# A change to a kernel

A Trainium2 kernel in raw Bass. Each change is traced through the code before it is run; then its result is given, and at the end why.

## The inputs

From the reference program:

~~~python
kernel_name = 'mk_dlrm_tower_d1_rec_r8_5e5980'
~~~

The reference program's inputs, by name, type and shape:

~~~text
r_dense_features: float32 [2048, 128]
ids: int32 [2048, 26]
tbl_0: float32 [1000, 128]
tbl_1: float32 [1250, 128]
tbl_2: float32 [12500, 128]
tbl_3: float32 [125000, 128]
tbl_4: float32 [1000, 128]
tbl_5: float32 [1000, 128]
tbl_6: float32 [12500, 128]
tbl_7: float32 [1250, 128]
tbl_8: float32 [1000, 128]
tbl_9: float32 [12500, 128]
tbl_10: float32 [12500, 128]
tbl_11: float32 [12500, 128]
tbl_12: float32 [1250, 128]
tbl_13: float32 [1000, 128]
tbl_14: float32 [12500, 128]
tbl_15: float32 [1250, 128]
tbl_16: float32 [12500, 128]
tbl_17: float32 [1000, 128]
tbl_18: float32 [12500, 128]
tbl_19: float32 [1250, 128]
tbl_20: float32 [1250, 128]
tbl_21: float32 [1250, 128]
tbl_22: float32 [1250, 128]
tbl_23: float32 [1000, 128]
tbl_24: float32 [1250, 128]
tbl_25: float32 [1000, 128]
W_top1: float32 [607, 512]
b_top1: float32 [512]
W_top2: float32 [512, 256]
b_top2: float32 [256]
W_top3: float32 [256, 1]
~~~

## The kernel

This version passes the check below.

~~~python
from contextlib import ExitStack
import concourse.bass as bass
from concourse import mybir
P = 128
ALU = mybir.AluOpType
ACT = mybir.ActivationFunctionType
F32 = mybir.dt.float32
I32 = mybir.dt.int32
F16 = mybir.dt.float16
U32 = mybir.dt.uint32
F32R = mybir.dt.float32r
SPREAD = (5, 6, 9, 24, 26)
def dlrm_tower(nc, dense, ids, tables, w1, w1_laid, b1, w2, b2, w3, out):
    B, D = dense.shape
    F = len(tables)
    N = F + 1
    H1, H2 = w1.shape[1], w2.shape[1]
    M1, M2 = H1 // P, H2 // P
    L2 = M1 * M2
    PAIRS = N * (N - 1) // 2
    R = 2 * P
    ROUNDS = B // R
    assert D == P and B % (2 * R) == 0 and w1.shape[0] == 2 * D + PAIRS
    PASSES = ROUNDS // 2
    Q = 4
    QS = P // Q
    J = N - 1
    JG = -(-J // Q)
    jcount = [min(JG, J - g * JG) for g in range(Q)]
    HALF = QS // 2
    ACT_Q = 3
    NA, ND = ACT_Q * Q + 1, (Q - ACT_Q) * Q
    rest = [f for f in range(N) if f not in SPREAD]
    groups = []
    for f in rest:
        g = groups[-1] if groups else None
        if g and len(g) < 4 and (len(g) == 1 or f - g[-1] == g[1] - g[0]):
            g.append(f)
        else:
            groups.append([f])
    NG = len(groups)
    X = len(SPREAD)
    V = tables[SPREAD[0] - 1].shape[0]
    KT = 8
    KP = V // KT
    assert V == KP * KT and KP <= P and all(tables[f - 1].shape[0] == V for f in SPREAD)
    KH = KT // 2
    PLACES = 6
    EARLY = 3
    assert X <= PLACES
    at_place = {k: k for k in range(X)}
    with ExitStack() as ctx:
        def sb(name, shape, dt=F32):
            return ctx.enter_context(nc.sbuf_tensor(name, shape, dt))
        def ps(name, shape):
            return ctx.enter_context(nc.psum_tensor(name, shape, F32))
        def sem(name):
            return ctx.enter_context(nc.semaphore(name))
        ident = sb("ident", [P, P])
        ones = sb("ones", [P, P])
        idx = [sb(f"idx{v}", [P, F], I32) for v in range(4)]
        rows = [sb(f"rows{u}", [P, len(rest), D]) for u in range(2)]
        vecs = [sb(f"vecs{s}", [P, 2, P, N]) for s in range(2)]
        inter = sb("inter", [P, JG + 1, P])
        x_hi = sb("x_hi", [P, JG + 1, R], F32R)
        x_lo = sb("x_lo", [P, JG + 1, R], F32R)
        w_hi = sb("w_hi", [P, JG + 1, H1], F32R)
        w_lo = sb("w_lo", [P, JG + 1, H1], F32R)
        w2_sb = sb("w2_sb", [P, M1, H2])
        w3_sb = sb("w3_sb", [P, M2])
        b1_sb = sb("b1_sb", [P, M1])
        b2_sb = sb("b2_sb", [P, M2])
        h1_sb = sb("h1_sb", [P, M1, R])
        h2_sb = sb("h2_sb", [P, M2, R])
        y_sb = sb("y_sb", [P, B // P])
        y_rows = sb("y_rows", [B // P, P])
        ids_all = h1_sb[:, 0:2, :].rearrange("p m r -> p (m r)")[:, 0:B // P * F].bitcast(I32).rearrange(
            "p (t f) -> p t f", f=F)
        w_dense2 = sb("w_dense2", [P, H1])
        ids_f = w_dense2[:, 0:B // P * X].rearrange("p (t k) -> p t k", k=X)
        ids_t = sb("ids_t", [X, B], F16)
        pick_f = inter[0:X, 0:X, :]
        pick = sb("pick", [X, X, P], F16)
        row_of_i = sb("row_of_i", [P, KT], I32)
        row_of = sb("row_of", [P, KT])
        stage = [sb(f"stage{s}", [P, KT * D]) for s in range(2)]
        WP = KT * D // H1
        N_PIECES = X + (JG + 1) // WP
        assert KT * D % H1 == 0 and (JG + 1) % WP == 0
        t_hi = sb("t_hi", [P, X, KT, D], F32R)
        t_lo = sb("t_lo", [P, X, KT, D], F32R)
        def piece(n, hi):
            if n < X:
                return (t_hi if hi else t_lo)[0:KP, n].rearrange("p t d -> p (t d)")
            a = (n - X) * WP
            return (w_hi if hi else w_lo)[:, a:a + WP, :].rearrange("p j n -> p (j n)")
        def staged_piece(n):
            return stage[n % 2][0:KP] if n < X else stage[n % 2][:]
        onehot = [sb(f"onehot{h}", [P, KH, R], F32R) for h in range(2)]
        vec_ps = [ps(f"vec_ps{k}", [P, 512]) for k in range(2)]
        dots_ps = ps("dots_ps", [P, 2, 512])
        h1_ps = ps("h1_ps", [P, M1 // 2, R])
        h2_ps = ps("h2_ps", [P, M2, R])
        ids_ps = ps("ids_ps", [P, 512])
        fetch_ps = ps("fetch_ps", [P, 512])
        ones_set = sem("ones_set")
        ident_made = sem("ident_made")
        picks_zero = sem("picks_zero")
        picks_made = sem("picks_made")
        picks_cast = sem("picks_cast")
        rows_counted = sem("rows_counted")
        rows_cast = sem("rows_cast")
        ids_in = sem("ids_in")
        ids_cast = sem("ids_cast")
        ids_turned = sem("ids_turned")
        ids_ready = sem("ids_ready")
        staged = [sem(f"staged{s}") for s in range(2)]
        hi_made = sem("hi_made")
        lo_made = sem("lo_made")
        pads_zero = sem("pads_zero")
        dense_w_in = sem("dense_w_in")
        mlp_w_in = sem("mlp_w_in")
        dense_w_sum = sem("dense_w_sum")
        x_hi_made = sem("x_hi_made")
        x_lo_made = sem("x_lo_made")
        idx_in = [sem(f"idx_in{v}") for v in range(4)]
        dense_in = [sem(f"dense_in{u}") for u in range(2)]
        gathered = [[sem(f"gathered{u}_{k}") for k in range(NG)] for u in range(2)]
        tiles_begun = sem("tiles_begun")
        transposed = sem("transposed")
        vecs_by_act = sem("vecs_by_act")
        vecs_by_dve = sem("vecs_by_dve")
        ids_spread = sem("ids_spread")
        compared = sem("compared")
        onehot_used = sem("onehot_used")
        fetched = sem("fetched")
        dots_done = sem("dots_done")
        inter_by_act = sem("inter_by_act")
        inter_by_dve = sem("inter_by_dve")
        h1_done = sem("h1_done")
        relu1_done = sem("relu1_done")
        h2_done = sem("h2_done")
        relu2_done = sem("relu2_done")
        y_done = sem("y_done")
        y_kept = sem("y_kept")
        y_turned = sem("y_turned")
        y_ready = sem("y_ready")
        out_written = sem("out_written")
        def groups_of(tiles):
            return (tiles + 2) * NG
        def items(i, r):
            if isinstance(i, int) and 2 * i + r + 1 == ROUNDS:
                return {}
            return {place: (k, i * (2 * X) + (r + 1) * X + k) for place, k in at_place.items()}
        def passes(eng, step):
            step((0, 0), None)
            with eng.Fori(0, PASSES - 1) as i:
                step((i, 1), (i, 0))
                step((i + 1, 0), (i, 1))
            step((PASSES - 1, 1), (PASSES - 1, 0))
            step(None, (PASSES - 1, 1))
        block = ctx.enter_context(nc.Block())
        @block.sync
        def _(sp):
            def load_idx(i, v):
                sp.dma_start(idx[v][:], ids[bass.ds(i * (4 * P) + v * P, P), :]).then_inc(idx_in[v], 16)
            def load_dense(i, v):
                u = v % 2
                sp.dma_start(rows[u][:, 0, :], dense[bass.ds(i * (4 * P) + v * P, P), :]).then_inc(dense_in[u], 16)
            load_idx(0, 0)
            sp.dma_start(ids_all, ids.rearrange("(t p) f -> p t f", p=P)).then_inc(ids_in, 16)
            for v in range(1, 4):
                load_idx(0, v)
            for v in range(2):
                load_dense(0, v)
            for n in range(N_PIECES):
                if n == X:
                    sp.wait_ge(ids_turned, 4)
                    sp.dma_start(w_dense2[:], w1[D + PAIRS:2 * D + PAIRS, :]).then_inc(dense_w_in, 16)
                if n >= 2:
                    sp.wait_ge(hi_made, n - 1)
                    sp.wait_ge(lo_made, n - 1)
                if n < X:
                    src = tables[SPREAD[n] - 1].rearrange("(p t) d -> p (t d)", t=KT)
                else:
                    src = w1_laid[:, (n - X) * WP * H1:(n - X + 1) * WP * H1]
                sp.dma_start(staged_piece(n), src).then_inc(staged[n % 2], 16)
                if n == 1:
                    with nc.allow_non_contiguous_dma(reason="a few hundred numbers, once"):
                        sp.dma_start(b1_sb[:], b1.rearrange("(m p) -> p m", p=P)).then_inc(mlp_w_in, 16)
                        sp.dma_start(b2_sb[:], b2.rearrange("(m p) -> p m", p=P)).then_inc(mlp_w_in, 16)
                        sp.dma_start(w3_sb[:], w3.rearrange("(m p) o -> p (m o)", p=P)).then_inc(mlp_w_in, 16)
                    sp.dma_start(w2_sb[:], w2.rearrange("(m p) n -> p m n", p=P)).then_inc(mlp_w_in, 16)
            def refill(i, v, more):
                sp.wait_ge(transposed, i * (4 * NG) + groups_of(v + 1))
                load_dense(*((i, v + 2) if v < 2 else (i + 1, v - 2)))
                if more:
                    load_idx(i + 1, v)
            with sp.Fori(0, PASSES - 1) as i:
                for v in range(4):
                    refill(i, v, True)
            for v in range(2):
                refill(PASSES - 1, v, False)
            sp.wait_ge(y_ready, 1)
            sp.dma_start(out.rearrange("(t p) o -> t (p o)", p=P), y_rows[:]).then_inc(out_written, 16)
            sp.wait_ge(out_written, 16)
        @block.gpsimd
        def _(pool):
            def gather_tile(v):
                for k, group in enumerate(groups):
                    for f in group:
                        if f:
                            nc.gpsimd.indirect_dma_start(
                                out=rows[v % 2][:, rest.index(f), :], out_offset=None, in_=tables[f - 1][:, :],
                                in_offset=bass.IndirectOffsetOnAxis(ap=idx[v][:, f - 1:f].bitcast(U32), axis=0),
                            ).then_inc(gathered[v % 2][k], 16)
            pool.iota(row_of_i[:], pattern=[[1, KT]], base=0, channel_multiplier=KT).then_inc(rows_counted, 1)
            pool.memset(ones[:], 1.0).then_inc(ones_set, 1)
            pool.memset(pick_f, 0.0).then_inc(picks_zero, 1)
            pool.wait_ge(ones_set, 1)
            pool.affine_select(out=ident[:], in_=ones[:], compare_op=ALU.is_equal, fill=0.0, base=0,
                               pattern=[[-1, P]], channel_multiplier=1).then_inc(ident_made, 1)
            pool.wait_ge(picks_zero, 1)
            pool.affine_select(out=pick_f, in_=pick_f, compare_op=ALU.not_equal, fill=1.0, base=0,
                               pattern=[[-1, X], [0, P]], channel_multiplier=1).then_inc(picks_made, 1)
            with pool.Fori(0, PASSES) as i:
                for v in range(4):
                    pool.wait_ge(idx_in[v], i * 16 + 16)
                    pool.wait_ge(transposed, i * (4 * NG) + groups_of(v - 1))
                    pool.sem_inc(tiles_begun, 1)
                    gather_tile(v)
        @block.tensor
        def _(pe):
            def transpose_rows(i, v, layer2_of=None):
                u = v % 2
                for k, group in enumerate(groups):
                    kk = v * NG + k
                    n_gathers = len([f for f in group if f])
                    pe.wait_ge(gathered[u][k], i * (32 * n_gathers) + (v // 2 + 1) * 16 * n_gathers)
                    if k == 0:
                        pe.wait_ge(dense_in[u], i * 32 + (v // 2 + 1) * 16)
                    freed = vecs_by_dve if kk % 2 else vecs_by_act
                    pe.wait_ge(freed, i * (2 * NG) + kk // 2 + 1)
                    for s, f in enumerate(group):
                        last = pe.transpose(vec_ps[kk % 2][:, s * P:(s + 1) * P], rows[u][:, rest.index(f), :],
                                            ident[:])
                    last.then_inc(transposed, 1)
                    if layer2_of:
                        layer2(*layer2_of, range(k * L2 // NG, (k + 1) * L2 // NG))
            def dots(i, v):
                end = (v + 1) * NG
                vs = vecs[v // 2][:, v % 2]
                pe.wait_ge(vecs_by_act, i * (2 * NG) + (end + 1) // 2 + 1)
                pe.wait_ge(vecs_by_dve, i * (2 * NG) + end // 2 + 1)
                if v % 2 == 0:
                    pe.wait_ge(fetched, i * (2 * X) + (v // 2 + 1) * X)
                for b in range(P):
                    q, n = b // QS, b % QS
                    o = (n % HALF) * J
                    last = pe.matmul(dots_ps[q * 32:q * 32 + N, n // HALF, o:o + J], vs[:, b, :],
                                     vs[:, b, 1:N], start=True, stop=True)
                last.then_inc(dots_done, 1)
            def spread_ids(round_, k):
                pe.matmul(ids_ps[:, 0:R], pick[:, k, :], ids_t[:, bass.ds(round_ * R, R)],
                          start=True, stop=True).then_inc(ids_spread, 1)
            def fetch(k, m, for_round):
                pe.wait_ge(compared, m * 2 + 2)
                if not (isinstance(m, int) and m == 0):
                    pe.wait_ge(fetched, m)
                for h in range(2):
                    for t in range(KH):
                        for part in (t_hi, t_lo):
                            last = pe.matmul(fetch_ps[:, 0:R], part[0:KP, k, h * KH + t, :], onehot[h][0:KP, t, :],
                                             start=(h == 0 and t == 0 and part is t_hi),
                                             stop=(h == 1 and t == KH - 1 and part is t_lo))
                    last.then_inc(onehot_used, 1)
                    if h == 0 and k < X - 1:
                        spread_ids(for_round, k + 1)
            def place(i, v, n):
                work = items(i, v // 2)
                if (v % 2) * 3 + n in work:
                    k, m = work[(v % 2) * 3 + n]
                    fetch(k, m, i * 2 + v // 2 + 1)
            def layer1(i, r, half):
                if half == 0:
                    pe.wait_ge(lo_made, N_PIECES)
                    pe.wait_ge(x_lo_made, i * 4 + (r + 1) * 2)
                    pe.wait_ge(y_kept, i * 2 + r + 1)
                else:
                    pe.wait_ge(relu1_done, i * (2 * M1) + r * M1 + M1 // 2)
                for m in range(M1 // 2):
                    c0 = (half * (M1 // 2) + m) * P
                    for jj in range(JG + 1):
                        w_h, w_l = w_hi[:, jj, c0:c0 + P], w_lo[:, jj, c0:c0 + P]
                        pe.matmul(h1_ps[:, m, :], w_h, x_hi[:, jj, :], start=(jj == 0), stop=False)
                        pe.matmul(h1_ps[:, m, :], w_h, x_lo[:, jj, :], start=False, stop=False)
                        last = pe.matmul(h1_ps[:, m, :], w_l, x_hi[:, jj, :], start=False, stop=(jj == JG))
                last.then_inc(h1_done, 1)
            def layer2(i, r, some):
                for n in some:
                    m, k = n // M1, n % M1
                    if n == 0:
                        pe.wait_ge(relu1_done, i * (2 * M1) + (r + 1) * M1)
                    last = pe.matmul(h2_ps[:, m, :], w2_sb[:, k, m * P:(m + 1) * P],
                                     h1_sb[:, k, :], start=(k == 0), stop=(k == M1 - 1))
                    if n == L2 - 1:
                        last.then_inc(h2_done, 1)
            def layer3(i, r):
                pe.wait_ge(relu2_done, i * (2 * M2) + (r + 1) * M2)
                for t in range(2):
                    for k in range(M2):
                        last = pe.matmul(h1_ps[:, 0, t:t + 1], h2_sb[:, k, t * P:(t + 1) * P], w3_sb[:, k:k + 1],
                                         start=(k == 0), stop=(k == M2 - 1))
                last.then_inc(y_done, 1)
            pe.wait_ge(ident_made, 1)
            pe.wait_ge(ids_cast, X)
            for n, bank in enumerate((vec_ps[0], vec_ps[1], ids_ps, fetch_ps)):
                for t in range(4):
                    last = pe.transpose(bank[0:X, t * P:(t + 1) * P], ids_f[:, 4 * n + t, :], ident[:])
                last.then_inc(ids_turned, 1)
            pe.wait_ge(ids_ready, 4)
            pe.wait_ge(picks_cast, 1)
            pe.sem_inc(transposed, groups_of(0))
            def fetch_first(items_):
                for k in items_:
                    pe.wait_ge(hi_made, k + 1)
                    pe.wait_ge(lo_made, k + 1)
                    fetch(k, k, 0)
            def step(now, prev):
                if now:
                    i, v = now[0], now[1] * 2
                if now and not prev:
                    spread_ids(0, 0)
                    fetch_first(range(EARLY))
                    transpose_rows(i, v)
                    fetch_first(range(EARLY, X))
                    spread_ids(1, 0)
                elif now:
                    if items(*now):
                        spread_ids(i * 2 + now[1] + 1, 0)
                    transpose_rows(i, v)
                if prev:
                    layer1(*prev, 0)
                if now:
                    place(i, v, 0)
                if prev:
                    layer1(*prev, 1)
                if now:
                    dots(i, v)
                    place(i, v, 1)
                    transpose_rows(i, v + 1, prev)
                    place(i, v, 2)
                else:
                    layer2(*prev, range(L2))
                if prev:
                    layer3(*prev)
                if now:
                    place(i, v + 1, 0)
                    dots(i, v + 1)
                    place(i, v + 1, 1)
                    place(i, v + 1, 2)
            pe.wait_ge(mlp_w_in, 64)
            passes(pe, step)
            pe.wait_ge(y_kept, ROUNDS + 1)
            pe.transpose(h2_ps[0:B // P, 0, 0:P], y_sb[:], ident[:]).then_inc(y_turned, 1)
        def copy_vecs(eng, copy, i, v, k, done):
            kk = v * NG + k
            group = groups[k]
            n = len(group)
            step = group[1] - group[0] if n > 1 else 1
            eng.wait_ge(transposed, i * (4 * NG) + groups_of(0) + kk + 1)
            copy(vecs[v // 2][:, v % 2, :, group[0]:group[-1] + 1:step].rearrange("p b f -> p f b"),
                 vec_ps[kk % 2][:, 0:n * P].rearrange("p (f b) -> p f b", f=n)).then_inc(done, 1)
        def copy_inter(copy, q, g, done):
            n = jcount[g]
            src = dots_ps[q * 32:q * 32 + N, :, 0:HALF * J].rearrange(
                "p h (s j) -> p j h s", j=J)[:, g * JG:g * JG + n]
            dst = inter[g * 32:g * 32 + N, 0:n, q * QS:(q + 1) * QS].rearrange("p j (h s) -> p j h s", h=2)
            copy(dst, src).then_inc(done, 1)
        @block.scalar
        def _(act):
            def copy_fetched(slot, k, m):
                act.wait_ge(onehot_used, m * 2 + 2)
                nc.scalar.copy(vecs[slot][:, :, :, SPREAD[k]],
                               fetch_ps[:, 0:R].rearrange("p (t b) -> p t b", t=2)).then_inc(fetched, 1)
            def place(i, v, n):
                work = items(i, v // 2)
                if (v % 2) * 3 + n in work:
                    k, m = work[(v % 2) * 3 + n]
                    copy_fetched((v // 2 + 1) % 2, k, m)
            act.sem_inc(vecs_by_act, 1)
            def split(n):
                act.wait_ge(staged[n % 2], 16 * (n // 2 + 1))
                if n == N_PIECES - 1:
                    act.wait_ge(dense_w_sum, 1)
                nc.scalar.copy(piece(n, True), staged_piece(n)).then_inc(hi_made, 1)
            for n in range(X + 2):
                if n < X:
                    split(n)
                if 2 <= n < EARLY + 2:
                    copy_fetched(0, n - 2, n - 2)
            def take_vectors(i, v):
                for k in range(NG):
                    if (v * NG + k) % 2 == 0:
                        copy_vecs(act, nc.scalar.copy, i, v, k, vecs_by_act)
            def take_products(i, v):
                act.wait_ge(dots_done, i * 4 + v + 1)
                if not (isinstance(i, int) and i == 0 and v == 0):
                    act.wait_ge(x_lo_made, i * 4 + v)
                for q in range(ACT_Q):
                    if q == 2:
                        place(i, v, 1)
                    for g in range(Q):
                        copy_inter(nc.scalar.copy, q, g, inter_by_act)
                nc.scalar.copy(inter[:, JG, :], vecs[v // 2][:, v % 2, :, 0]).then_inc(inter_by_act, 1)
                act.wait_ge(inter_by_act, i * (4 * NA) + (v + 1) * NA)
                act.wait_ge(inter_by_dve, i * (4 * ND) + (v + 1) * ND)
                nc.scalar.copy(x_hi[:, :, (v % 2) * P:(v % 2 + 1) * P], inter[:]).then_inc(x_hi_made, 1)
            def rectify(i, r, what):
                if what < 2:
                    act.wait_ge(h1_done, i * 4 + r * 2 + what + 1)
                    for m in range(M1 // 2):
                        k = what * (M1 // 2) + m
                        nc.scalar.activation(h1_sb[:, k, :], h1_ps[:, m, :], ACT.Relu,
                                             bias=b1_sb[:, k:k + 1]).then_inc(relu1_done, 1)
                else:
                    act.wait_ge(h2_done, i * 2 + r + 1)
                    for m in range(M2):
                        nc.scalar.activation(h2_sb[:, m, :], h2_ps[:, m, :], ACT.Relu,
                                             bias=b2_sb[:, m:m + 1]).then_inc(relu2_done, 1)
            def step(now, prev):
                if now:
                    i, v = now[0], now[1] * 2
                    take_vectors(i, v)
                    if not prev:
                        for k in range(EARLY, X):
                            copy_fetched(0, k, k)
                if prev:
                    rectify(*prev, 0)
                if now:
                    place(i, v, 0)
                if prev:
                    rectify(*prev, 1)
                if now:
                    take_products(i, v)
                    take_vectors(i, v + 1)
                if prev:
                    rectify(*prev, 2)
                if now:
                    place(i, v, 2)
                    place(i, v + 1, 0)
                    if not prev:
                        for n in range(X, N_PIECES):
                            split(n)
                    take_products(i, v + 1)
                    place(i, v + 1, 2)
            act.wait_ge(mlp_w_in, 64)
            act.wait_ge(pads_zero, 1)
            passes(act, step)
        @block.vector
        def _(dve):
            def compare(m):
                dve.wait_ge(ids_spread, m + 1)
                for h in range(2):
                    if not (isinstance(m, int) and m == 0):
                        dve.wait_ge(onehot_used, m * 2 - 1 + h)
                    dve.tensor_tensor(
                        onehot[h][0:KP], ids_ps[0:KP, 0:R].rearrange("p (o r) -> p o r", o=1).to_broadcast([KP, KH, R]),
                        row_of[0:KP, h * KH:(h + 1) * KH].rearrange("p (t o) -> p t o", o=1).to_broadcast([KP, KH, R]),
                        ALU.is_equal).then_inc(compared, 1)
            def place(i, v, n):
                work = items(i, v // 2)
                if (v % 2) * 3 + n in work:
                    k, m = work[(v % 2) * 3 + n]
                    if k < X - 1:
                        compare(m + 1)
            dve.sem_inc(vecs_by_dve, 1)
            dve.sem_inc(y_kept, 1)
            dve.wait_ge(ids_in, 16)
            for k, f in enumerate(SPREAD):
                dve.tensor_copy(ids_f[:, :, k], ids_all[:, :, f - 1]).then_inc(ids_cast, 1)
            dve.wait_ge(rows_counted, 1)
            dve.tensor_copy(row_of[:], row_of_i[:]).then_inc(rows_cast, 1)
            dve.wait_ge(picks_made, 1)
            dve.tensor_copy(pick[:], pick_f).then_inc(picks_cast, 1)
            for n, bank in enumerate((vec_ps[0], vec_ps[1], ids_ps, fetch_ps)):
                dve.wait_ge(ids_turned, n + 1)
                dve.tensor_copy(ids_t[:, n * 512:(n + 1) * 512], bank[0:X, :]).then_inc(ids_ready, 1)
            dve.wait_ge(rows_cast, 1)
            dve.wait_ge(picks_cast, 1)
            dve.memset(inter[:], 0.0).then_inc(pads_zero, 1)
            def split(n):
                dve.wait_ge(hi_made, n + 1)
                dve.tensor_tensor(piece(n, False), staged_piece(n), piece(n, True).bitcast(F32),
                                  ALU.subtract).then_inc(lo_made, 1)
            for k in range(X):
                split(k)
                if k < EARLY:
                    compare(k)
            def split_weights():
                for n in range(X, N_PIECES):
                    if n == N_PIECES - 1:
                        dve.wait_ge(dense_w_in, 16)
                        dve.wait_ge(staged[n % 2], 16 * (n // 2 + 1))
                        dense_part = stage[n % 2][:, (WP - 1) * H1:WP * H1]
                        dve.tensor_tensor(dense_part, dense_part, w_dense2[:], ALU.add).then_inc(dense_w_sum, 1)
                    split(n)
            def take_vectors(i, v):
                for k in range(NG):
                    if (v * NG + k) % 2 == 1:
                        copy_vecs(dve, dve.tensor_copy, i, v, k, vecs_by_dve)
            def take_products(i, v):
                dve.wait_ge(dots_done, i * 4 + v + 1)
                for q in range(ACT_Q, Q):
                    for g in range(Q):
                        copy_inter(dve.tensor_copy, q, g, inter_by_dve)
                place(i, v, 1)
                dve.wait_ge(x_hi_made, i * 4 + v + 1)
                mine = slice((v % 2) * P, (v % 2 + 1) * P)
                dve.tensor_tensor(x_lo[:, :, mine], inter[:], x_hi[:, :, mine].bitcast(F32),
                                  ALU.subtract).then_inc(x_lo_made, 1)
            def step(now, prev):
                if now:
                    i, v = now[0], now[1] * 2
                    if prev and items(*now):
                        compare(items(*now)[0][1])
                    take_vectors(i, v)
                    if not prev:
                        for m in range(EARLY, X + 1):
                            compare(m)
                    place(i, v, 0)
                    take_products(i, v)
                    take_vectors(i, v + 1)
                    place(i, v, 2)
                if prev:
                    dve.wait_ge(y_done, prev[0] * 2 + prev[1] + 1)
                    dve.tensor_copy(y_sb[:, bass.ds(prev[0] * 4 + prev[1] * 2, 2)],
                                    h1_ps[:, 0, 0:2]).then_inc(y_kept, 1)
                if now:
                    place(i, v + 1, 0)
                    if not prev:
                        split_weights()
                    take_products(i, v + 1)
                    place(i, v + 1, 2)
            passes(dve, step)
            dve.wait_ge(y_turned, 1)
            dve.tensor_copy(y_rows[:], h2_ps[0:B // P, 0, 0:P]).then_inc(y_ready, 1)
TABLES = [f"tbl_{f}" for f in range(26)]
INPUTS = ["r_dense_features", "ids", *TABLES, "W_top1", "b_top1", "W_top2", "b_top2", "W_top3"]
def lay_out_w1(w1):
    import numpy as np
    n, d, quadrants = 27, 128, 4
    places = -(-(n - 1) // quadrants)
    laid = np.zeros((128, places + 1, w1.shape[1]), w1.dtype)
    for i in range(n - 1):
        for j in range(i + 1, n):
            g, jj = divmod(j - 1, places)
            laid[32 * g + i, jj] = w1[d + i * n - i * (i + 1) // 2 + j - i - 1]
    laid[:, places] = w1[:d]
    return laid.reshape(128, -1)
def kernel(**inputs):
    import numpy as np
    import concourse.bacc as bacc
    from concourse.bass_utils import run_bass_kernel_spmd
    nc = bacc.Bacc("TRN2", target_bir_lowering=False, num_devices=1)
    given = {name: np.ascontiguousarray(inputs[name]) for name in INPUTS}
    given["W_top1_laid"] = lay_out_w1(given["W_top1"])
    arrays, aps = {}, {}
    for name, a in given.items():
        arrays[f"in_{name}"] = a
        aps[name] = nc.dram_tensor(f"in_{name}", a.shape, mybir.dt.from_np(a.dtype), kind="ExternalInput").ap()
    batch = aps["r_dense_features"].shape[0]
    out = nc.dram_tensor("out", (batch, 1), F32, kind="ExternalOutput").ap()
    dlrm_tower(nc, aps["r_dense_features"], aps["ids"], [aps[t] for t in TABLES], aps["W_top1"],
               aps["W_top1_laid"], aps["b_top1"], aps["W_top2"], aps["b_top2"], aps["W_top3"], out)
    r = run_bass_kernel_spmd(nc, [arrays], core_ids=[0])
    return r.results[0]["out"]
~~~

## The check

Each version is built for the chip and then run in the instruction-level simulator with its race detector on. The run must end, and the outputs must be finite and agree with the reference within bounds. A version can fail by a data race, a semaphore race, a deadlock, NaN or inf, wrong values, a read of memory that it has not written, or a refusal by the build. The simulator fills memory that was never written with NaN and refuses most reads of bytes that still belong to an earlier tile.

## Change 1, to the kernel above

~~~diff
--- before.py
+++ after.py
@@ -413,6 +413,7 @@
                     for g in range(Q):
                         copy_inter(nc.scalar.copy, q, g, inter_by_act)
                 nc.scalar.copy(inter[:, JG, :], vecs[v // 2][:, v % 2, :, 0]).then_inc(inter_by_act, 1)
+            def split_input(i, v):
                 act.wait_ge(inter_by_act, i * (4 * NA) + (v + 1) * NA)
                 act.wait_ge(inter_by_dve, i * (4 * ND) + (v + 1) * ND)
                 nc.scalar.copy(x_hi[:, :, (v % 2) * P:(v % 2 + 1) * P], inter[:]).then_inc(x_hi_made, 1)
@@ -444,6 +445,7 @@
                 if now:
                     take_products(i, v)
                     take_vectors(i, v + 1)
+                    split_input(i, v)
                 if prev:
                     rectify(*prev, 2)
                 if now:
@@ -453,6 +455,7 @@
                         for n in range(X, N_PIECES):
                             split(n)
                     take_products(i, v + 1)
+                    split_input(i, v + 1)
                     place(i, v + 1, 2)
             act.wait_ge(mlp_w_in, 64)
             act.wait_ge(pads_zero, 1)
@@ -515,6 +518,7 @@
                     for g in range(Q):
                         copy_inter(dve.tensor_copy, q, g, inter_by_dve)
                 place(i, v, 1)
+            def split_input(i, v):
                 dve.wait_ge(x_hi_made, i * 4 + v + 1)
                 mine = slice((v % 2) * P, (v % 2 + 1) * P)
                 dve.tensor_tensor(x_lo[:, :, mine], inter[:], x_hi[:, :, mine].bitcast(F32),
@@ -532,6 +536,7 @@
                     take_products(i, v)
                     take_vectors(i, v + 1)
                     place(i, v, 2)
+                    split_input(i, v)
                 if prev:
                     dve.wait_ge(y_done, prev[0] * 2 + prev[1] + 1)
                     dve.tensor_copy(y_sb[:, bass.ds(prev[0] * 4 + prev[1] * 2, 2)],
@@ -541,6 +546,7 @@
                     if not prev:
                         split_weights()
                     take_products(i, v + 1)
+                    split_input(i, v + 1)
                     place(i, v + 1, 2)
             passes(dve, step)
             dve.wait_ge(y_turned, 1)
~~~

### Trace

1. Hunks in order.
- ACT `take_products` ends after the copy to `inter[:, JG, :]`. The waits on `inter_by_act` and `inter_by_dve` and the `x_hi` copy become `split_input`.
- ACT `step`: `split_input(i, v)` follows `take_vectors(i, v + 1)`.
- ACT `step`: `split_input(i, v + 1)` directly follows `take_products(i, v + 1)`.
- DVE `take_products` ends after `place(i, v, 1)`. The `x_hi_made` wait and the `x_lo` subtract become `split_input`.
- DVE `step`: `split_input(i, v)` comes after `take_vectors(i, v + 1)` and `place(i, v, 2)`.
- DVE `step`: `split_input(i, v + 1)` precedes `place(i, v + 1, 2)`, as before.
No shape, bank or space changes.

2. Constants. `rest` has 22 entries in groups [0-3], [4,7], [8,10], [11-14], [15-18], [19-22], [23,25], so NG=7. NA=13, ND=4. Each tile still makes one `x_hi_made` and one `x_lo_made`, so the formulas `i * 4 + v + 1` hold.

3. Deadlock, first step (0,0), v=0? ACT now needs the transposes of tile 1 before `x_hi` of tile 0. PE runs `dots(0,0)`, place 1, then `transpose_rows(0,1)`. These need `gathered`, `dense_in`, and the freed counts from both engines' `take_vectors`, none of which needs `x_hi` or `x_lo`. Place 1 on PE needs `fetched`, which ACT supplies at its earlier places. DVE reaches `split_input(0,0)` without needing ACT's `x_hi`, and ACT's wait for `inter_by_dve` >= 4 is met by DVE's earlier `take_products`.

4. DVE `place(i, v, 2)` before the split: k=2 calls `compare(m+1)`, needing `ids_spread` >= m+2 and `onehot_used` up to 2m+2. PE supplies both in `fetch(2, m)`, after the transposes; that waits on `fetched` >= m, given by ACT's place 1 inside `take_products(i, v)` at `q == 2`. ACT's `place(i, v, 2)` is not needed there. No cycle.

5. With `prev`: PE `layer2` pieces inside `transpose_rows(i, v+1, prev)` wait on `relu1_done`, raised by `rectify(*prev, 1)` before `take_products`. `layer3` waits on `relu2_done`; ACT's `rectify(*prev, 2)` follows `split_input(i, v)`, which needs only DVE's old copies. DVE waits on `y_done` after its own split, and `x_hi_made` is already on the way. Closed. In step (0,0) `split_weights` comes after DVE's split of tile 0, and ACT's `split(n)` comes after its own, so `dense_w_sum` is reachable. The last step has only `prev` and calls no split.

6. Does a late `x_hi` overwrite what `layer1(prev)` reads? ACT has passed `rectify(*prev, 1)`, which waits for `h1_done` of the second half; PE matmuls complete in order. `x_lo` follows through `x_hi_made`. The next `layer1` waits for `x_lo_made` of both tiles.

7. May `dots(i, v+1)` overwrite `dots_ps` while tile v is still read? PE waits on `vecs_by_act` and `vecs_by_dve` for all of tile v+1. Those copies are issued after each engine's `copy_inter` of tile v. Formerly the split's self-wait also lay between. The Trainium skill states ScalarE and VectorE queues are strict FIFO, and that a VectorE op that follows waits for the pipe to drain, so a later copy's increment follows the earlier reads. The bank changes hands through these counts.

8. `inter` reuse. ACT's tile v+1 copies wait on `x_lo_made` >= i*4+v+1, which covers both readers. DVE's copies of tile v+1 write `inter` columns 96..127 after DVE's own `x_lo` subtract read them. The old order had `vecs_by_dve` and `dots_done` between; now the `dots_done` chain stems from copies before the subtract. Does anything else separate them? ACT's `x_hi` read is covered by the `x_hi_made` wait. In the steps with `prev`, the subtract's own read is covered only by DVE program order: a same-engine write after read, with the `y_sb` copy and possibly `compare` between. The FIFO and per-op drain keep that read ahead of the write; the skill's stale case is read after write. The code's `dve.wait_ge(picks_cast, 1)` before the memset shows the author once waited for such a pair, so some doubt about the detector remains.

9. Read after write on `inter` by the splits: ACT waits `inter_by_act` >= (v+1)*13 and `inter_by_dve` >= (v+1)*4; DVE follows by `x_hi_made`. Could DVE add tile v+1 counts before ACT's wait for tile v is met? DVE is held by `x_hi_made` first. Middle trip i=1, v=2: the wait is 52+39=91 and 16+12=28, matching three tiles past four.

10. `vecs` reads: the JG copy reads half v%2, while `take_vectors(i, v+1)` writes the other half; the following step's slot differs, and the self-wait intervenes.

11. Weighing: no cycle, stale value or count error appears. The riskiest access is DVE's rewrite of `inter` after its own subtract, held by in-order execution on that engine; ACT's side is closed by `act.wait_ge(x_lo_made, i * 4 + v)`. A pass is forecast, with a data race there as the alternative.

Verdict before the run: it passes the check (chance of passing: 68 in 100).

### Result

The version failed with a data race.

~~~text
RaceCondition: Single-core race (core 0)
WRITE(inter) without proper synchronization with prior op READ(inter) which is DVE instruction #79, but this WRITE is only synchronized with DVE instructions through #78.
Prior Instruction I-3523 : DVE TensorTensor wait:S[x_hi_made]>=R[DVE_tmp_3477] out=[dt.float32r@x_lo_set:[[2048, 128], [256, 8], [1, 128]]] in=[dt.float32@inter_set:[[1024, 128], [1, 1024]], dt.float32@x_hi_set:[[2048, 128], [256, 8], [1, 128]]] op=AluOpType.subtract  update:S[x_lo_made]++1
Current Instruction I-3548 : DVE TensorCopy wait:S[dots_done]>=R[DVE_tmp_3545] out=[dt.float32@inter_set+96:[[1024, 27], [128, 7], [1, 32]]] in=[dt.float32@dots_ps_set+98304:[[1024, 27], [1, 7], [512, 2], [26, 16]]]  update:S[inter_by_dve]++1
~~~

## Trying a fix

Step 8 found it: I-3523, DVE #79, is the `x_lo` subtract reading `inter`; I-3548 rewrites `inter` from column 96, synchronized only through #78 by `dots_done`. DVE `take_products` needs ACT's completion wait on `x_lo_made`; program order does not supply it.

~~~diff
--- before.py
+++ after.py
@@ -515,4 +515,6 @@
             def take_products(i, v):
                 dve.wait_ge(dots_done, i * 4 + v + 1)
+                if not (isinstance(i, int) and i == 0 and v == 0):
+                    dve.wait_ge(x_lo_made, i * 4 + v)
                 for q in range(ACT_Q, Q):
                     for g in range(Q):
~~~

Before tile number i * 4 + v, exactly that many subtracts have been issued, so the wait covers the latest one, also across loop trips, and cannot block on later work. The moved splits stay. The remaining risk is a hidden race on `dots_ps`, whose handover now rests on later `vecs_by_act` and `vecs_by_dve` counts; the message's wording 'through #78' suggests such counts cover earlier instructions of the engine. Chance of passing: 90 in 100.

The patched version passed the check.

The run confirms that a DVE completion wait on `x_lo_made` removes the reported race and that the moved splits end without deadlock; the patched version was not run on a chip. The patch cures the fault. At even v the wait repeats what `vecs_by_dve` and `dots_done` already give; at odd v, in the steps with `prev`, it supplies the order that the move took away. A wait for the new count right after the subtract in `split_input` would give the same order; that form was not run.

## Why change 1 failed

In the passing kernel the subtract stood before `take_vectors(i, v + 1)`, and PE's `dots` waits on `vecs_by_dve` from those later copies, so `dots_done` also proved the subtract finished. The message gives the deciding rule: program order on DVE does not count as completion.

For a chip, the Trainium skill's VectorE page calls a same-engine read-after-write between consecutive ops unsafe without a wait; it does not settle this write after read.

The trace in hindsight. Step 8 reached the exact pair, then closed it with "The FIFO and per-op drain keep that read ahead of the write". That took issue order on one engine for completion order. The skill's VectorE page denies that the drain is a data-visibility fence, and says a next op that is not held starts earlier. Its measured stale case is a read after write; that the hazard here is a write after read does not turn issue order into completion.

The printed code held the counter-evidence: `dve.wait_ge(picks_cast, 1)` before `dve.memset(inter[:], 0.0)` guards a DVE read of `pick_f`, part of `inter`, against a DVE write. Step 8 cited it and still passed it as "some doubt". Step 7 uses the same drain argument for `dots_ps`; its semaphore counts, attached to later ACT and DVE copies, are the better ground, and the patched version keeps that order and passed. Step 11 named the right alternative but ranked it second, and its "held by in-order execution on that engine" repeats the false ground of step 8.

To carry over. When an instruction is moved later on its engine, check whether its completion was proved only by a semaphore on a later instruction that now precedes it. For a same-engine overwrite on DVE in raw Bass, find a wait or an explicit drain that covers the earlier read, as this race detector does not accept DVE program order.
